# A change to a kernel

A Trainium2 kernel in raw Bass. Each change is traced through the code before it is run; then its result is given, and at the end why.

## The inputs

From the reference program:

~~~python
kernel_name = 'mk_seq_preln_d2_jaxref_r8_e9e58f'
~~~

The reference program's inputs, by name, type and shape:

~~~text
L0_attn_x: float32 [16, 256, 128]
L0_attn_Wq: float32 [128, 128]
L0_attn_bq: float32 [128]
L0_attn_Wk: float32 [128, 128]
L0_attn_bk: float32 [128]
L0_attn_Wv: float32 [128, 128]
L0_attn_bv: float32 [128]
L0_attn_Wg: float32 [128, 128]
L0_attn_bg: float32 [128]
L0_attn_Wo: float32 [128, 128]
L0_attn_bo: float32 [128]
L0_attn_gamma: float32 [128]
L0_attn_beta: float32 [128]
L0_ffn_gate_w: float32 [128, 64]
L0_ffn_gate_b: float32 [64]
L0_ffn_w1: float32 [64, 128, 512]
L0_ffn_b1: float32 [64, 512]
L0_ffn_w2: float32 [64, 512, 128]
L0_ffn_b2: float32 [64, 128]
L1_attn_W_kv_down: float32 [128, 128]
L1_attn_W_k_up: float32 [128, 128]
L1_attn_W_v_up: float32 [128, 128]
L1_attn_W_q: float32 [128, 128]
L1_attn_W_q_rope: float32 [128, 32]
L1_attn_W_k_rope: float32 [128, 32]
L1_attn_W_o: float32 [128, 128]
L1_ffn_Wr: float32 [8, 128]
L1_ffn_W1: float32 [8, 512, 128]
L1_ffn_W2: float32 [8, 128, 256]
~~~

## The kernel

This version passes the check below. Parts that the changes do not touch are left out, as marked.

~~~python
from contextlib import ExitStack
import numpy as np
import concourse.bass as bass
from concourse import mybir
ALU = mybir.AluOpType
ACT = mybir.ActivationFunctionType
AX = mybir.AxisListType
F32 = mybir.dt.float32
BF16 = mybir.dt.bfloat16
U32 = mybir.dt.uint32
U8 = mybir.dt.uint8
F16 = mybir.dt.float16
P = 128
B, T = 16, 256
NTOK = B * T
NT = NTOK // P
GT = 4
GN = GT * P
NG = NT // GT
# ... lines 20 to 25 left out
HB = P // 2
NB3 = 2 * P + 64
NCONST = 4
E0, K0, CAP, H0 = 64, 3, 64, 512
# ... lines 30 to 32 left out
NPAIR = E0 // 2
NH, HD, DR = 16, 8, 32
SCORE_SCALE = float(1.0 / np.sqrt(HD + DR))
ND = NH // 2
# ... lines 37 to 40 left out
KS = KM + 2
MASKED = -1e30
E1, K1, F1 = 8, 2, 256
REG = NTOK
ND1 = NTOK * K1 // P + E1
# ... lines 46 to 51 stand in the diff
UNITS = 2 * GB
F32R = mybir.dt.float32r
NROUND = E0 // RING
PX = P + 2
NPLACE = NTOK * K1
PAIRS = RING // 2
NQ = 4
class Chain:
    def __init__(self, eng, sem, group, n, base=0, first=0):
        self.eng, self.sem, self.base, self.n, self.k = eng, sem, group * n + base, n, first
    def __call__(self, ins):
        self.k += 1
        ins.then_inc(self.sem, 1)
        self.eng.wait_ge(self.sem, self.base + self.k)
    def end(self, last=None):
        last = self.n if last is None else last
        assert self.k == last, (self.k, last)
def after(g, n):
    return not isinstance(g, int) or g >= n
def within(g, n):
    return not isinstance(g, int) or g < n
class Group:
# ... lines 74 to 80 stand in the diff
            if there(k):
                stage(Group(j, p, k))
    full = lags // 2 + ahead
    for s in range(2 * full):
        step(s // 2, s % 2, lambda k: 0 <= s - k)
# ... lines 86 to 93 stand in the diff
    return g * (ND // 2) + (i - 3) // 2
def build(nc, x, first_w, first_b, w1, b1t, w2, b2, second_w, W1t, W2t, out, const, masks, rope):
    with ExitStack() as ctx:
        def sb(name, shape, dt=F32):
            return ctx.enter_context(nc.sbuf_tensor("sb_" + name, shape, dt))
# ... lines 99 to 103 left out
        rows1_in = nc.dram_tensor("rows1_in", [E1 * REG, PX], F32).ap()
        rows1_out = nc.dram_tensor("rows1_out", [NPLACE, P], F32).ap()
        pairbank = [ctx.enter_context(nc.psum_tensor(f"banks{i}", [P, 1024], F32)) for i in range(2)]
        bank = [pairbank[i // 2][:, i % 2 * 512:(i % 2 + 1) * 512] for i in range(4)]
        bank += [ctx.enter_context(nc.psum_tensor(f"bank{i}", [P, 512], F32)) for i in range(4, 8)]
        X = sb("X", [P, NT, P])
        cst = sb("cst", [P, 2 * P + E0 + ND1 + 3 * NT])
        iota_t = cst[:, 2 * P + E0:2 * P + E0 + ND1]
        iota128 = cst[:, 2 * P + E0 + ND1:2 * P + E0 + ND1 + NT]
        places, ids = (cst[:, 2 * P + E0 + ND1 + (1 + i) * NT:2 * P + E0 + ND1 + (2 + i) * NT] for i in range(2))
        ident = cst[:, 0:128]
# ... lines 115 to 117 left out
        ones = sb("ones", [P, P], BF16)
# ... lines 119 to 198 left out
        ones8 = sb("ones8", [P, E1])
# ... lines 200 to 202 left out
        gsum = sb("gsum", [P, NT])
# ... lines 204 to 223 left out
        xg = sb("xg", [P, 2, GT, PX])
# ... lines 225 to 231 left out
        ohp1 = sb("ohp1", [P, GT, K1, E1])
        M1 = sb("M1", [P, E1, GT + 1])
        M1b = sb("M1b", [P, E1, GT], BF16)
        before1 = sb("before1", [P, E1, GT + 1], BF16)
        within1 = sb("within1", [P, E1, GT + 1])
# ... lines 237 to 248 stand in the diff
        gw1 = sb("gw1", [P, NT, K1])
        xd = sb("xd", [P, NQ1, PX])
        dest = sb("dest", [P, LAP1], U32)
        xdT = sb("xdT", [P, 2, P])
        sg = sb("sg", [P, 2, F1])
        ac = sb("ac", [P, 2, F1])
        acT = sb("acT", [P, 2, F1])
        yd = sb("yd", [P, NQ1, P])
# ... lines 257 to 272 left out
        s_put = [sem("s_put0"), sem("s_put1")]
# ... lines 274 to 276 left out
        s_xs = [sem(f"s_xs{i}") for i in range(NQ)]
        s_xsTp, s_xsT, s_h, s_hs, s_hTp, s_hT, s_gT, s_yp, s_ys = (
            sem(n) for n in ("s_xsTp", "s_xsT", "s_h", "s_hs", "s_hTp", "s_hT", "s_gT", "s_yp", "s_ys"))
        s_yo = [sem(f"s_yo{i}") for i in range(NQ)]
        s_out = sem("s_out")
        s_w2c, s_pre = sem("s_w2c"), sem("s_pre")
        s_gexp, s_gsub = sem("s_gexp"), sem("s_gsub")
        s_gat = [sem("s_gat0"), sem("s_gat1")]
# ... lines 285 to 287 left out
        (s_xa, s_xaTp, s_xaT, s_foldp, s_fold, s_q1p, s_qh, s_ql, s_ropep, s_rt, s_kp, s_kh, s_kl, s_v1p, s_v1, s_rot, s_rh, s_rl,
         s_parts, s_max, s_maxr, s_ms, s_mTp, s_mT, s_st, s_exp, s_pv, s_raw, s_rawTp, s_norm,
         s_attTp, s_attT, s_wo1, s_x3, s_xg, s_xgTp, s_xgT, s_lg1, s_M1, s_pos1, s_row1) = (
            sem(n) for n in ("s_xa s_xaTp s_xaT s_foldp s_fold s_q1p s_qh s_ql s_ropep s_rt s_kp s_kh s_kl s_v1p s_v1 s_rot s_rh s_rl "
                             "s_parts s_max s_maxr s_ms s_mTp s_mT s_st s_exp s_pv s_raw s_rawTp s_norm "
                             "s_attTp s_attT s_wo1 s_x3 s_xg s_xgTp s_xgT s_lg1 s_M1 s_pos1 s_row1").split())
# ... lines 294 to 302 stand in the diff
        s_fin1, s_fin = s_name, s_oh
        s_tot, s_tiles = sem("s_tot"), sem("s_tiles")
        s_xmore, s_place, s_dest = (sem(n) for n in ("s_xmore", "s_place", "s_dest"))
        s_sg, s_ac, s_acTp = s_q, s_k, s_g
        s_acT, s_ydp, s_yd = (sem(n) for n in "s_acT s_ydp s_yd".split())
        s_choice, choice_from = s_w, 32 * NROUND
        s_scaled, ended = s_cross, NG
        s_zero1 = sem("s_zero1")
# ... lines 311 to 315 left out
        def stands_alone(eng):
            eng.sem_inc(s_step, 1)
# ... lines 318 to 320 left out
        def _(sp):
            sp.dma_start(X[:, 0:GT, :], x[0:GN, :].rearrange("(t p) d -> p t d", p=P)).then_inc(s_x, 16)
# ... lines 323 to 326 left out
            sp.dma_start(X[:, GT:NT, :], x[GN:NTOK, :].rearrange("(t p) d -> p t d", p=P)).then_inc(s_xmore, 16)
# ... lines 328 to 331 left out
            def weights(pair, i):
                e = pair * 2
                sp.dma_start(w1r[:, 2 * i:2 * i + 2, :], w1[bass.ds(e, 2)].rearrange("e d h -> d e h")).then_inc(s_w[i], 16)
                sp.dma_start(w2r[:, 2 * i:2 * i + 2].rearrange("p e c d -> p (e c) d"),
                             w2[bass.ds(e, 2)].rearrange("e (c p) d -> p (e c) d", p=P)).then_inc(s_w[i], 16)
            def store(pair, q):
                sp.wait_ge(s_ys, pair + 1)
                sp.dma_start(slots_out[bass.ds(pair * P, P), :], ys[:, q, :]).then_inc(s_yo[q], 16)
# ... lines 340 to 343 left out
            for a in range(8):
                sp.dma_start(z1[4 * a:4 * a + 4].rearrange("a p n -> p a n"), zrow[:].unsqueeze(1).broadcast_to([P, 4, 8 * PX])).then_inc(s_zero1, 16)
# ... lines 346 to 355 left out
            for q in range(NQ):
                sp.wait_ge(s_yo[q], 16 * (NPAIR // NQ))
# ... lines 358 to 368 left out
            def fill(grp, i, h):
# ... lines 370 to 373 left out
                if after(g, 1) or i >= RD:
                    sp.wait_ge(s_st, 4 * (g * ND + i - RD) + 2 + 2 * h)
# ... lines 376 to 379 left out
                if h == 0 and isinstance(g, int) and g == 1 and i == 4:
                    sp.dma_start(w1d[:], W1t.rearrange("p (e n) -> p e n", e=E1)).then_inc(s_w2c, 16)
# ... lines 382 to 385 left out
                return lambda grp: stage(grp, k, *args), lag
            slots_of = []
            for i in range(ND):
                slots_of += [on(i, 3, fill, 1), on(i, 4, fill, 0)]
# ... lines 390 to 399 stand in the diff
            def tile_after(t, q):
                sp.wait_ge(s_xsTp, NPAIR + t - NQ1 + 1)
                stands_alone(sp)
# ... lines 403 to 417 stand in the diff
                sp.wait_ge(s_put[q], put_from[q] + 16 * (ND1 // NQ1))
            for g in range(NG):
                sp.dma_start(choice[g].rearrange("p (t k) d -> p t (k d)", k=K1), rows_t[:, g * GT:(g + 1) * GT, :]
                             ).then_inc(s_choice[g], 16)
            for g in range(NG):
                sp.wait_ge(s_fin, ended + g + 1)
                sp.dma_start(out_t[:, g * GT:(g + 1) * GT, :], X[:, g * GT:(g + 1) * GT, :]).then_inc(s_out, 16)
            sp.wait_ge(s_out, 16 * NG)
        @block.gpsimd
        def _(pool):
# ... lines 428 to 431 left out
            def scale_shift(i, grp):
                g = grp.g
                mine = slice(None), bass.ds(g * GT, GT)
# ... lines 435 to 438 left out
                pool.tensor_tensor(shift, nm[:, i, :], scale, ALU.mult).then_inc(s_rs[i], 1)
            def beta(grp):
# ... lines 441 to 444 left out
                pool.tensor_tensor(xt, xt, beta_b.unsqueeze(1).broadcast_to([P, GT, P]), ALU.add).then_inc(s_beta, 1)
# ... lines 446 to 448 left out
            for p in range(2):
                pool.wait_ge(s_xfst[p], 16 * (NG // 2))
            for pair in range(NPAIR):
                q = pair % NQ
                if pair >= NQ:
                    pool.wait_ge(s_xsTp, pair - NQ + 1)
                pool.indirect_dma_start(
                    out=xs[:, q, :], out_offset=None, in_=xf_rows[:, :],
                    in_offset=bass.IndirectOffsetOnAxis(ap=sid[:, pair:pair + 1], axis=0),
                    bounds_check=NTOK - 1, oob_is_err=False).then_inc(s_tok[q], 16)
            for q in range(NQ):
                pool.wait_ge(s_yo[q], 16 * (NPAIR // NQ))
            def is_first(g):
                return isinstance(g, int) and g == 0
            def gather0(grp):
# ... lines 464 to 467 left out
                pool.tensor_copy(gidx[:, grp.par, :, 0:K0], gslot[:, bass.ds(grp.g * GT, GT), :]).then_inc(s_gidx, 1)
                pool.wait_ge(s_gidx, grp.g + 1)
                stands_alone(pool)
                for t in range(GT):
                    for k in range(K0):
                        pool.indirect_dma_start(
                            out=R[:, grp.par, t * K0 + k, :], out_offset=None, in_=slots_out[:, :],
                            in_offset=bass.IndirectOffsetOnAxis(ap=gidx[:, grp.par, t, k:k + 1], axis=0),
                            bounds_check=NSLOT0 - 1, oob_is_err=False).then_inc(s_gat[t // 2 if is_first(grp.g) else grp.par], 16)
            def power3(grp):
                if not is_first(grp.g):
                    scale_shift(3, grp)
            def power4(grp):
                g, p = grp.g, grp.par
                power(4, grp)
# ... lines 483 to 488 stand in the diff
                pool.wait_ge(s_place, g + 1)
# ... lines 490 to 510 stand in the diff
            def norm_in(grp):
                act.wait_ge(s_xnTp, grp.g + 1)
                act.activation(xnT[:], bank[0][:], ACT.Copy).then_inc(s_xnT, 1)
            def queries_keys(grp):
                g, p = grp.g, grp.par
# ... lines 516 to 519 left out
            def gate(grp):
                act.wait_ge(s_g, grp.g + 1)
                act.activation(G[:, grp.par], bank[1][:], ACT.Sigmoid, bias=bg_c).then_inc(s_ge, 1)
            def cross(grp):
                act.wait_ge(s_cross, grp.g + 1)
                act.activation(AXT[:], bank[4][:, 0:GB * P].rearrange("p (b n) -> p b n", b=GB), ACT.Copy).then_inc(s_axt, 1)
            def assembled(grp):
# ... lines 527 to 530 left out
                act.activation(AD[:, grp.par], bank[2][:], ACT.Copy).then_inc(s_ad, 1)
            def attended(grp):
                act.wait_ge(s_av, grp.g + 1)
                act.activation(OT[:], bank[3][:], ACT.Copy).then_inc(s_ot, 1)
            def state_values(grp):
# ... lines 536 to 539 left out
                act.activation(V[:, grp.par].rearrange("p t d -> p (t d)"), bank[3][:], ACT.Copy).then_inc(s_ve_, 1)
            def router_in0(grp):
                act.wait_ge(s_xfTp, grp.g + 1)
                act.activation(xfT[:], bank[7][:], ACT.Copy).then_inc(s_xfT, 1)
            def logits0(grp):
                act.wait_ge(s_lg, grp.g + 1)
                act.activation(lg[:].rearrange("p t e -> p (t e)"), bank[7][:, 0:GT * E0], ACT.Copy).then_inc(s_lgc, 1)
# ... lines 547 to 614 left out
            def norm1_in(grp):
                act.wait_ge(s_xaTp, grp.g + 1)
                act.activation(xaT[:], bank[2][:], ACT.Copy).then_inc(s_xaT, 1)
# ... lines 618 to 628 left out
            def upper(grp, side):
# ... lines 630 to 632 left out
                act.activation(qkh[:, side], bank[2][:], ACT.Copy).then_inc((s_qh, s_kh)[side], 1)
            def values_in(grp):
                act.wait_ge(s_v1p, grp.g + 1)
                act.activation(V1[:, grp.par, :, :, 0:HD], bank[2][:].rearrange("p (t h d) -> p t h d", t=GT, h=NH), ACT.Copy).then_inc(s_v1, 1)
            def shift_rows(grp, i):
                g, r = grp.g, i % RD
                act.wait_ge(s_mTp, g * ND + i + 1)
                if after(g, 1) or i >= 2:
                    act.wait_ge(s_shift[(i - 2) % RD], 32 * g + (16 * (1 + (i - 2) // RD) if i >= 2 else 0))
                act.activation(mT[:, i % 2, :], bank[7][0:16, 0:P], ACT.Copy).then_inc(s_mT, 1)
                act.wait_ge(s_mT, g * ND + i + 1)
                act.dma_start(SQ[KM:KS, 2 * r:2 * r + 2, :].bitcast(F32), mT[:, i % 2, :]).then_inc(s_shift[r], 16)
            def exponentials(grp, i, n):
                act.wait_ge(s_st, (grp.g * ND + i) * 4 + n + 1)
                act.activation(PT[:, i % 2, n, :], bank[4 + n % 2][:, P:512], ACT.Exp, scale=SCORE_SCALE).then_inc(s_exp, 1)
            def raw_out(grp, i):
                act.wait_ge(s_pv, grp.g * (ND // 2) + i // 2 + 1)
                act.activation(raw[:], bank[6][:], ACT.Copy).then_inc(s_raw, 1)
            def attended_in(grp):
                act.wait_ge(s_attTp, grp.g + 1)
                act.activation(attT[:], bank[3][:], ACT.Copy).then_inc(s_attT, 1)
            def router_in(grp):
                act.wait_ge(s_xgTp, grp.g + 1)
                act.activation(xgT[:], bank[3][:], ACT.Copy).then_inc(s_xgT, 1)
# ... lines 657 to 662 left out
            own, late = NOW - 1, NOW + 1
            early_on = {1: [(lambda grp: upper(grp, 0), own)], 3: [(lambda grp: upper(grp, 1), own)], 4: [(values_in, own)]}
            late_on = {0: [(norm1_in, own)], 1: [(attended_in, late)], 3: [(rope_upper, own)], 5: [(router_in, late)], 7: [(combined_norm, 1)]}
            slots_of = []
            for i in range(ND):
                k, lag = next_duo(i, 2)
                slots_of += [some(i, 0)] + early_on.get(i, []) + [some(i, 1)]
# ... lines 670 to 689 stand in the diff
                    if q + AHEAD < left:
# ... lines 691 to 707 stand in the diff
                    last = act.activation(scaled[g][:, t, :], choice[g][:, t * K1 + 1, :], ACT.Copy, scale=gw1[:, g * GT + t, 1:2])
                last.then_inc(s_scaled, 1)
        @block.vector
        def _(dve):
            dve.memset(mhalf[:], -0.5)
# ... lines 713 to 732 left out
            def moments(i, link):
# ... lines 734 to 739 left out
                dve.tensor_scalar(ve[:, i, :], mv[:, i, :, 1], EPS, None, ALU.add).then_inc(s_ve[i], 1)
# ... lines 741 to 985 left out
            def combined_moments(grp):
                moments(3, combined_links(grp, 1))
            def rotate(grp):
# ... lines 989 to 991 left out
            def rope_lower(grp):
# ... lines 993 to 995 left out
            def lower(grp, side):
                dve.wait_ge((s_qh, s_kh)[side], grp.g + 1)
                dve.tensor_tensor(qkl[:, side], bank[2][:], qkh[:, side].bitcast(F32), ALU.subtract).then_inc((s_ql, s_kl)[side], 1)
            def maxima(grp, i, n):
# ... lines 1000 to 1004 left out
                if n == UNITS - 1:
                    dve.wait_ge(s_maxr, u * UNITS + UNITS)
                    mm = m.rearrange("p h b c -> p (h b) c")
                    upper, lower = (ms[:, i % 2, 8 * j:8 * j + 8].rearrange("p (a c) -> p a c", c=2) for j in range(2))
                    dve.tensor_tensor(mm[:, :, 1], mm[:, :, 1], mm[:, :, 2], ALU.max).then_inc(s_ms, 1)
                    dve.wait_ge(s_ms, 3 * u + 1)
                    dve.tensor_scalar(upper, mm[:, :, 0:2], -1.0, None, ALU.mult).then_inc(s_ms, 1)
                    dve.wait_ge(s_ms, 3 * u + 2)
                    dve.scalar_tensor_tensor(lower, mm[:, :, 0:2], -1.0, upper.bitcast(F32), ALU.mult, ALU.subtract).then_inc(s_ms, 1)
            def divide(grp, m):
                g = grp.g
                n = g * (ND // 2) + m
                dve.wait_ge(s_rawTp, n + 1)
                if m == 0 and after(g, 1):
                    dve.wait_ge(s_attTp, g)
                v4 = bank[7][:].rearrange("p (c j b d) -> p c j b d", c=2, j=4, b=GB)
                dve.reciprocal(rec[:].rearrange("p c j b -> p (c j b)"), bank[7][:].rearrange("p (a d) -> p a d", d=32)[:, :, HD]).then_inc(s_norm, 1)
                dve.wait_ge(s_norm, 2 * n + 1)
                for c in range(2):
                    last = dve.tensor_tensor(
                        att[:, c::2, 4 * m * HD:4 * (m + 1) * HD].rearrange("p b (j d) -> p j b d", j=4),
                        v4[:, c, :, :, 0:HD], rec[:, c].unsqueeze(3).broadcast_to([P, 4, GB, HD]), ALU.mult)
                last.then_inc(s_norm, 1)
            def output_sums(grp):
# ... lines 1029 to 1033 left out
                dve.sem_inc(s_x3, 1)
                sums(4, link, xt)
                link.end(2)
            def output_moments(grp):
# ... lines 1038 to 1040 left out
            def output_norm(grp):
                g, p = grp.g, grp.par
                if after(g, 2):
                    dve.wait_ge(s_scat1[p], 16 * GT * K1 * grp.half)
                normalize(4, grp, X[:, bass.ds(g * GT, GT), :], xg[:, p, :, 0:P]).then_inc(s_xg, 1)
            def choose1(grp):
# ... lines 1047 to 1059 left out
            def count1(grp):
# ... lines 1061 to 1066 left out
                                       ixg.rearrange("p t k -> p (t k)").unsqueeze(2).broadcast_to([P, GT * K1, E1]), ALU.is_equal))
                oh_e = oh1[:].rearrange("p t k e -> p k e t")
                dve.tensor_tensor(M1b[:], oh_e[:, 0], oh_e[:, 1], ALU.add)
                link(dve.tensor_tensor(M1[:, :, 1:GT + 1], oh_e[:, 0], oh_e[:, 1], ALU.add))
                link(dve.tensor_tensor_scan(before1[:].rearrange("p e t -> p (e t)"), within1[:].rearrange("p e t -> p (e t)"),
# ... lines 1072 to 1077 stand in the diff
                ixg, posg = ixa[:, bass.ds(g * GT, GT), :], posa[:, bass.ds(g * GT, GT), :]
                dve.wait_ge(s_pos1, g + 1)
                dve.tensor_copy(M1[:, :, 0], before1[:, :, GT])
                link(dve.tensor_tensor(ohp1[:], oh1[:], bank[3][:, 256:256 + GT * E1].rearrange("p (e t) -> p t e", t=GT).unsqueeze(2)
                                       .broadcast_to([P, GT, K1, E1]), ALU.mult))
                link(dve.tensor_reduce(posg, ohp1[:], AX.X, ALU.add))
                if after(g, 2):
                    dve.wait_ge(s_scat1[p], 16 * GT * K1 * grp.half)
# ... lines 1086 to 1091 stand in the diff
                return lambda grp: maxima(grp, k, n), lag
            def division(i):
                return lambda grp: divide(grp, (i - 3) // 2 % (ND // 2)), NOW if i >= 3 else late
            def choices(k):
                def stage(grp):
                    if isinstance(grp.g, int) and grp.g == 1:
                        if k == K0 - 1:
                            combine(grp, 0, K0)
# ... lines 1100 to 1107 stand in the diff
            for i in range(ND):
                slots_of.append(unit(i, 2, 1))
# ... lines 1110 to 1145 stand in the diff
            def d_dest(t, q, lap):
                dve.wait_ge(s_xs[q % NQ1], 16 * (lap * (LAP1 // NQ1) + q // NQ1 + 1))
                if q >= LAP1 or not isinstance(lap, int) or lap:
                    dve.wait_ge(s_yd, t - LAP1 + NQ1 + 1)
                dve.scalar_tensor_tensor(dest[:, q % LAP1:q % LAP1 + 1], xd[:, q % NQ1, P + 1:PX], tl[:, 0, bass.ds(t, 1)],
                                         xd[:, q % NQ1, P:P + 1], ALU.not_equal, ALU.add).then_inc(s_dest, 1)
            def lap_of(lap, left=ND1):
                for q in range(LAP1):
                    t = lap * LAP1 + q
                    d_turn(t, q % 2)
                    if q + AHEAD < left:
# ... lines 1157 to 1170 stand in the diff
                    last = dve.scalar_tensor_tensor(X[:, g * GT + t, :], choice[g][:, t * K1, :], gw1[:, g * GT + t, 0:1],
                                                    X[:, g * GT + t, :], ALU.mult, ALU.add)
                last.then_inc(s_fin1, 1)
                dve.wait_ge(s_fin1, ended + g + 1)
                dve.wait_ge(s_scaled, ended + g + 1)
                xt = X[:, g * GT:(g + 1) * GT, :]
                dve.tensor_tensor(xt, xt, scaled[g], ALU.add).then_inc(s_fin, 1)
        @block.tensor
        def _(pe):
# ... lines 1180 to 1200 left out
            def state_values(grp):
# ... lines 1202 to 1206 left out
                for t in range(GT):
                    last = pe.matmul(bank[3][:, t * P:(t + 1) * P], xnT[:, t * P:(t + 1) * P], wv_sb[:], start=False, stop=True,
                                     skip_group_check=True)
# ... lines 1210 to 1213 left out
            def level(grp, lo, hi):
                g, p = grp.g, grp.par
                for lv in range(lo, hi):
# ... lines 1217 to 1230 left out
                    else:
                        for t in range(GT):
                            for h in range(2):
                                mine = slice(t * P + h * HB, t * P + (h + 1) * HB)
# ... lines 1235 to 1264 left out
            def output(grp):
                pe.wait_ge(s_ot, grp.g + 1)
                bias(bank[4][:], bo_r, GT, P)
                for t in range(GT):
                    last = pe.matmul(bank[4][:, t * P:(t + 1) * P], OT[:, t * P:(t + 1) * P], wo_sb[:], start=False, stop=True,
                                     skip_group_check=True)
# ... lines 1271 to 1279 left out
            def logits0(grp):
                pe.wait_ge(s_xfT, grp.g + 1)
                bias(bank[7][:, 0:GT * E0], gb_r, GT, E0)
                for t in range(GT):
                    last = pe.matmul(bank[7][:, t * E0:(t + 1) * E0], xfT[:, t * P:(t + 1) * P], gw_sb[:], start=False, stop=True,
                                     skip_group_check=True)
# ... lines 1286 to 1340 left out
            def ahead(lap, i, n):
# ... lines 1342 to 1393 left out
            def max_scores(grp, i, n):
# ... lines 1395 to 1406 left out
                pe.matmul(bank[b][:, P:3 * P], identb[:], maskq[:].rearrange("p a b -> p (a b)"), start=False, stop=True,
                          skip_group_check=True).then_inc(s_max, 1)
# ... lines 1409 to 1432 left out
            def values(grp, i):
                g, p = grp.g, grp.par
                pe.wait_ge(s_exp, (g * ND + i + 1) * 4)
                if i == 0:
                    pe.wait_ge(s_v1, g + 1)
                if i % 2 == 0 and (i or after(g, 1)):
                    pe.wait_ge(s_raw, g * (ND // 2) + i // 2)
                c0 = (i % 2) * T
                for n in range(4):
                    h, b = n // 2, n % 2
                    pe.matmul(bank[6][32 * n:32 * n + 32, c0:c0 + T], V1[:, p, 2 * b, 2 * i + h, :], PT[:, i % 2, n, P:3 * P],
                              start=True, stop=False, tile_position=(0, 32 * n), skip_group_check=True)
                for n in range(4):
                    h, b = n // 2, n % 2
                    last = pe.matmul(bank[6][32 * n:32 * n + 32, c0 + P:c0 + T], V1[:, p, 2 * b + 1, 2 * i + h, :], PT[:, i % 2, n, 0:P],
                              start=False, stop=True, tile_position=(0, 32 * n), skip_group_check=True)
                if i % 2:
                    last.then_inc(s_pv, 1)
            def turn_values(grp, m):
                g = grp.g
                n = g * (ND // 2) + m
                pe.wait_ge(s_raw, n + 1)
                pe.wait_ge(s_mT, g * ND + (2 * m + 5 if m < 2 or within(g, NG - 1) else ND))
                if m or after(g, 1):
                    pe.wait_ge(s_norm, 2 * n)
                for c in range(4):
                    at = (c % 2 * 2 + c // 2) * P
                    last = pe.transpose(bank[7][:, at:at + P], raw[:, c * P:(c + 1) * P], ident)
                last.then_inc(s_rawTp, 1)
            def attended_in(grp):
                g = grp.g
                pe.wait_ge(s_norm, 2 * (g + 1) * (ND // 2))
                if after(g, 1):
                    pe.wait_ge(s_row1, g)
# ... lines 1467 to 1469 left out
            def output1(grp):
# ... lines 1471 to 1474 left out
            def router_in(grp):
                g, p = grp.g, grp.par
                pe.wait_ge(s_xg, g + 1)
                pe.wait_ge(s_rl, g + 3 if within(g, NG - 2) else NG)
# ... lines 1479 to 1481 left out
            def logits1(grp):
# ... lines 1483 to 1485 left out
                last.then_inc(s_lg1, 1)
            def earlier1(grp):
                g = grp.g
                pe.wait_ge(s_M1, g + 1)
# ... lines 1490 to 1495 stand in the diff
            def on(i, n, stage, *args):
                k, lag = next_duo(i, n)
                return lambda grp: stage(grp, k, *args), lag
            def back(i):
# ... lines 1500 to 1505 left out
            slots_of = []
            for i in range(ND):
                slots_of += [on(i, 0, scores, 0), on(i, 2, max_scores, 1)]
                if i % 2:
                    slots_of.append(turned(i))
# ... lines 1511 to 1528 stand in the diff
                for c in range(2):
                    last = pe.transpose(bank[4 + p][:, c * P:(c + 1) * P], ac[:, p, c * P:(c + 1) * P], ident)
                last.then_inc(s_acTp, 1)
            def d_out(t, p, e, first):
                pe.wait_ge(s_acT, t + 1)
                if not first:
                    pe.wait_ge(s_yd, t - 1)
# ... lines 1536 to 1538 left out
                last.then_inc(s_ydp, 1)
            def expert(t):
                return pe.value_load(tli[0:1, 0, bass.ds(t, 1)], min_val=0, max_val=E1 - 1)
            def lap_of(lap, first=False, left=ND1):
                base = lap * LAP1
# ... lines 1544 to 1549 stand in the diff
                    if q + AHEAD + 1 < left:
                        d_in(t + AHEAD + 1, (q + AHEAD + 1) % NQ1, lap * (LAP1 // NQ1) + (q + AHEAD + 1) // NQ1)
# ... lines 1552 to 1564 stand in the diff
    cst = np.zeros((P, 2 * P + E0 + ND1 + 3 * NT), np.float32)
    cst[:, 0:P] = np.eye(P)
    cst[:, P:2 * P] = np.triu(np.ones((P, P)), 1)
    cst[:, 2 * P:2 * P + E0] = np.arange(E0)
    cst[:, 2 * P + E0:2 * P + E0 + ND1] = np.arange(ND1)
# ... lines 1570 to 1612 left out
~~~

## The check

Each version is built for the chip and then run in the instruction-level simulator with its race detector on. The run must end, and the outputs must be finite and agree with the reference within bounds. A version can fail by a data race, a semaphore race, a deadlock, NaN or inf, wrong values, a read of memory that it has not written, or a refusal by the build. The simulator fills memory that was never written with NaN and refuses most reads of bytes that still belong to an earlier tile.

## Change 1, to the kernel above

~~~diff
--- before.py
+++ after.py
@@ -46,6 +46,10 @@
 ND1 = (ND1 + 7) // 8 * 8
 LAP1 = 8
 NQ1 = 4
+EARLY = 40
+READY = 5
+AMONG = 32
+ROUTED = 11
 AHEAD = 2
 NOW = 3
 FILLS = 16 * 3
@@ -74,7 +78,7 @@
     def __init__(self, j, p, k):
         self.par, self.half = (p - k) % 2, j + (p - k) // 2
         self.g = self.half * 2 + self.par
-def steps(eng, stages, ahead=0):
+def steps(eng, stages, ahead=0, leave=0):
     lags = 1 + max(k for _, k in stages)
     def step(j, p, there):
         for stage, k in stages:
@@ -86,8 +90,10 @@
     with eng.Fori(full, NG // 2) as j:
         for p in range(2):
             step(j, p, lambda k: True)
-    for s in range(NG, NG + lags - 1):
+    for s in range(NG, NG + lags - 1 - leave):
         step(s // 2, s % 2, lambda k: s - k < NG)
+def counted(g):
+    return isinstance(g, int) and g in (READY, NG - 1)
 def next_duo(i, n):
     return ((i + n) % ND, NOW if i + n < ND else NOW - 1)
 def turned_pairs(g, i):
@@ -237,12 +243,15 @@
         srow1 = sb("srow1", [P, 2, GT, K1], U32)
         w1d = sb("w1d", [P, E1, 2 * F1])
         w2d = sb("w2d", [P, E1, 2, P])
+        counts = sb("counts", [P, 2, E1])
         ntile = sb("ntile", [P, E1])
+        used = sb("used", [P, E1])
+        more_used = sb("more_used", [P, E1])
         tend = sb("tend", [P, E1])
         tw = sb("tw", [P, E1])
         cmp1 = sb("cmp1", [P, E1, NT])
-        cmp2 = sb("cmp2", [P, ND1, E1])
-        cmp3 = sb("cmp3", [P, ND1, E1])
+        cmp2 = sb("cmp2", [P, EARLY, E1])
+        cmp3 = sb("cmp3", [P, EARLY, E1])
         tl = sb("tl", [P, 2, ND1])
         tli = sb("tli", [P, 2, ND1], mybir.dt.int32)
         gt1 = sb("gt1", [P, NT, K1])
@@ -294,9 +303,9 @@
         s_fill, fill_from = [[sem(f"s_fill{i}") for i in range(RD)], s_yo], [0, 16 * (NPAIR // NQ)]
         s_shift = [sem(f"s_shift{i}") for i in range(RD)]
         s_scat1 = [sem("s_scat1_0"), sem("s_scat1_1")]
-        s_put = s_put + s_scat1
-        s_tok, tok_end = s_gat + s_put[:2], 16 * (NPAIR // NQ)
-        put_from = [tok_end] * 2 + [16 * GT * K1 * (NG // 2)] * 2
+        s_tok, tok_end = s_gat + s_put, 16 * (NPAIR // NQ)
+        s_put = s_put + s_gat
+        put_from = [tok_end] * 2 + [tok_end + 16 * K0 * 2 + 16 * GT * K0 * (NG // 2 - 1 + p) for p in range(2)]
         c_C, c_R, c_Q = c_W, c_F, c_H
         from_C, from_R, from_Q = 6 * NG, 2 * NG, 12 * NG
         c_T = sem("c_T")
@@ -390,10 +399,6 @@
                 if i in (1, 3):
                     slots_of.append(((lambda side: lambda grp: write_parts(grp, side))(i // 2), NOW - 1))
             steps(sp, slots_of, 1)
-            for p in range(2):
-                sp.wait_ge(s_scat1[p], 16 * GT * K1 * (NG // 2))
-            sp.wait_ge(s_zero1, 16 * 8)
-            sp.wait_ge(s_tiles, 1)
             def tile_in(t, q):
                 row = sp.value_load(tli[0:1, 1, bass.ds(t, 1)], min_val=0, max_val=E1 * REG - P)
                 sp.dma_start(xd[:, q, :], rows1_in[bass.ds(row, P), :]).then_inc(s_xs[q], 16)
@@ -403,15 +408,21 @@
                 sp.wait_ge(s_dest, t - NQ1 + 1)
                 stands_alone(sp)
                 tile_in(t, q)
+            for p in range(2):
+                sp.wait_ge(s_scat1[p], 16 * GT * K1 * ((READY + 2 - p) // 2))
+            sp.wait_ge(s_zero1, 16 * 8)
+            sp.wait_ge(s_tiles, 1)
             for q in range(NQ1):
                 tile_in(q, q)
-            for t in range(NQ1, NQ1 + AHEAD):
-                tile_after(t, t % NQ1)
-            with sp.Fori(0, ND1 // NQ1 - 2) as lap:
+            with sp.Fori(1, EARLY // NQ1) as lap:
                 for q in range(NQ1):
-                    tile_after(lap * NQ1 + q + NQ1 + AHEAD, (q + AHEAD) % NQ1)
-            for t in range(ND1 - NQ1 + AHEAD, ND1):
-                tile_after(t, t % NQ1)
+                    tile_after(lap * NQ1 + q, q)
+            for p in range(2):
+                sp.wait_ge(s_scat1[p], 16 * GT * K1 * (NG // 2))
+            sp.wait_ge(s_tiles, 2)
+            with sp.Fori(EARLY // NQ1, ND1 // NQ1) as lap:
+                for q in range(NQ1):
+                    tile_after(lap * NQ1 + q, q)
             out_t = out.rearrange("(t p) d -> p t d", p=P)
             rows_t = rows1_out.rearrange("(t p k) d -> p t (k d)", p=P, k=K1)
             for q in range(NQ1):
@@ -483,6 +494,10 @@
                 if after(g, 2):
                     pool.wait_ge(s_scat1[p], 16 * GT * K1 * grp.half)
                 pool.tensor_copy(xg[:, p, :, P], places[:, bass.ds(g * GT, GT)]).then_inc(s_place, 1)
+            def scatter_rows(p, t, k):
+                pool.indirect_dma_start(
+                    out=rows1_in[:, :], out_offset=bass.IndirectOffsetOnAxis(ap=srow1[:, p, t, k:k + 1], axis=0),
+                    in_=xg[:, p, t, :], in_offset=None, bounds_check=E1 * REG - 1, oob_is_err=False).then_inc(s_scat1[p], 16)
             def scatter1(grp):
                 g, p = grp.g, grp.par
                 pool.wait_ge(s_row1, g + 1)
@@ -490,21 +505,28 @@
                 stands_alone(pool)
                 for t in range(GT):
                     for k in range(K1):
-                        pool.indirect_dma_start(
-                            out=rows1_in[:, :], out_offset=bass.IndirectOffsetOnAxis(ap=srow1[:, p, t, k:k + 1], axis=0),
-                            in_=xg[:, p, t, :], in_offset=None, bounds_check=E1 * REG - 1, oob_is_err=False,
-                        ).then_inc(s_scat1[p], 16)
+                        scatter_rows(p, t, k)
             pool.wait_ge(s_zero1, 16 * 8)
-            steps(pool, [(power4, NOW + 1), (gather0, 0), (power3, 1), (scatter1, NOW + 1)], 1)
-            with pool.Fori(0, ND1 // LAP1) as lap:
+            steps(pool, [(power4, NOW + 1), (gather0, 0), (power3, 1), (scatter1, NOW + 1)], 1, leave=1)
+            last = Group(NG // 2 - 1, 1, 0)
+            def tile_out(t, q):
+                pool.wait_ge(s_dest, t + 1)
+                pool.wait_ge(s_yd, t + 1)
+                stands_alone(pool)
+                pool.indirect_dma_start(
+                    out=rows1_out[:, :], out_offset=bass.IndirectOffsetOnAxis(ap=dest[:, q:q + 1], axis=0),
+                    in_=yd[:, q % NQ1, :], in_offset=None, bounds_check=NPLACE - 1, oob_is_err=False).then_inc(s_put[q % NQ1], 16)
+            power4(last)
+            for t in range(AMONG):
+                if 0 <= t - ROUTED < GT * K1:
+                    if t == ROUTED:
+                        pool.wait_ge(s_row1, NG)
+                        pool.wait_ge(s_place, NG)
+                    scatter_rows(last.par, (t - ROUTED) // K1, (t - ROUTED) % K1)
+                tile_out(t, t % LAP1)
+            with pool.Fori(AMONG // LAP1, ND1 // LAP1) as lap:
                 for q in range(LAP1):
-                    t = lap * LAP1 + q
-                    pool.wait_ge(s_dest, t + 1)
-                    pool.wait_ge(s_yd, t + 1)
-                    stands_alone(pool)
-                    pool.indirect_dma_start(
-                        out=rows1_out[:, :], out_offset=bass.IndirectOffsetOnAxis(ap=dest[:, q:q + 1], axis=0),
-                        in_=yd[:, q % NQ1, :], in_offset=None, bounds_check=NPLACE - 1, oob_is_err=False).then_inc(s_put[q % NQ1], 16)
+                    tile_out(lap * LAP1 + q, q)
         @block.scalar
         def _(act):
             act.wait_ge(s_const, 16 * NCONST)
@@ -670,20 +692,20 @@
                 if i % 2 == 0:
                     slots_of.append(of_pair(i))
                 slots_of += [some(i, 2)] + late_on.get(i, []) + [some(i, 3), (shifts(k), lag)]
-            steps(act, slots_of, 1)
-            act.wait_ge(s_gsub, 2)
-            act.activation(gt1[:], gw1[:], ACT.Exp).then_inc(s_gexp, 1)
+            steps(act, slots_of, 1, leave=1)
+            last = Group(NG // 2 - 1, 1, 0)
             def d_in(t, p):
                 act.wait_ge(s_xsTp, NPAIR + t + 1)
-                act.activation(xdT[:, p], bank[p][:, 0:P], ACT.Copy).then_inc(s_xsT, 1)
+                act.activation(xdT[:, p], bank[0][:, 0:P], ACT.Copy).then_inc(s_xsT, 1)
             def d_silu(t, p):
                 act.wait_ge(s_h, NPAIR + t + 1)
-                act.activation(sg[:, p], bank[2 + p][:, F1:2 * F1], ACT.Silu).then_inc(s_sg, 1)
+                act.activation(sg[:, p], bank[1 + p][:, F1:2 * F1], ACT.Silu).then_inc(s_sg, 1)
             def d_out(t, p, q, wait):
                 act.wait_ge(s_ydp, t + 1)
                 if wait is not None:
                     act.wait_ge(s_put[q], put_from[q] + 16 * wait)
                 act.activation(yd[:, q], bank[6 + p][:, 0:P], ACT.Copy).then_inc(s_yd, 1)
+            among = {0: attended_in, 7: router_in}
             def lap_of(lap, wait, left=ND1):
                 for q in range(NQ1):
                     t, p = lap * NQ1 + q, q % 2
@@ -691,17 +713,24 @@
                         d_silu(t + AHEAD, p)
                     if q + AHEAD + 1 < left:
                         d_in(t + AHEAD + 1, 1 - p)
+                    if isinstance(t, int) and t in among:
+                        among[t](last)
                     d_out(t, p, q, wait)
+            raw_out(last, ND - 1)
             d_in(0, 0)
             d_in(1, 1)
             d_silu(0, 0)
             d_in(2, 0)
             d_silu(1, 1)
             lap_of(0, None)
-            with act.Fori(1, ND1 // NQ1 - 1) as lap:
+            for lap in range(1, AMONG // NQ1):
+                lap_of(lap, lap)
+            with act.Fori(AMONG // NQ1, ND1 // NQ1 - 1) as lap:
                 lap_of(lap, lap)
             lap_of(ND1 // NQ1 - 1, ND1 // NQ1 - 1, left=NQ1)
-            act.wait_ge(s_tiles, 2)
+            act.wait_ge(s_gsub, 2)
+            act.activation(gt1[:], gw1[:], ACT.Exp).then_inc(s_gexp, 1)
+            act.wait_ge(s_tiles, 3)
             for g in range(NG):
                 act.wait_ge(s_choice[g], choice_from + 16)
                 for t in range(GT):
@@ -1072,6 +1101,7 @@
                                             M1[:].rearrange("p e t -> p (e t)"), 0.0, ALU.mult, ALU.add))
                 dve.sem_inc(s_M1, 1)
                 link.end(7)
+            tiles = Chain(dve, c_T, 0, 33, base=8)
             def place1(grp):
                 g, p = grp.g, grp.par
                 link = Chain(dve, c_Q, g, 10, base=from_Q, first=7)
@@ -1086,6 +1116,42 @@
                 link(dve.scalar_tensor_tensor(srow1[:, p], ixg, float(REG), posg, ALU.mult, ALU.add))
                 dve.sem_inc(s_row1, 1)
                 link.end()
+                if counted(g):
+                    tiles(dve.tensor_copy(counts[:, int(g > READY)], bank[3][:, 384:384 + E1]))
+            def first_tiles(grp):
+                if not (isinstance(grp.g, int) and grp.g == NG - 1):
+                    return
+                tiles(dve.tensor_scalar(counts[:, 0], counts[:, 0], 1.0 - P, None, ALU.add))
+                tiles(dve.tensor_tensor(cmp1[:], counts[:, 0].unsqueeze(2).broadcast_to([P, E1, NT]),
+                                        iota128.unsqueeze(1).broadcast_to([P, E1, NT]), ALU.is_gt))
+                tiles(dve.tensor_reduce(ntile[:], cmp1[:], AX.X, ALU.add))
+                tiles(dve.tensor_tensor_scan(tend[:], ones8[:], ntile[:], 0.0, ALU.mult, ALU.add))
+                dve.tensor_scalar(tw[:], ntile[:], -float(P), float(REG), ALU.mult, ALU.add)
+                tiles(dve.tensor_tensor(used[:], ntile[:], tend[:], ALU.subtract))
+                tiles(dve.tensor_scalar(used[:], used[:], float(EARLY), 0.0, ALU.add, ALU.max))
+                tiles(dve.tensor_tensor(used[:], used[:], ntile[:], ALU.min))
+                dve.memset(more_used[:, E1 - 1:E1], 0.0)
+                tiles(dve.tensor_tensor(more_used[:, 0:E1 - 1], used[:, 1:E1], used[:, 0:E1 - 1], ALU.subtract))
+            def list_tiles(n, t0):
+                mine = slice(t0, t0 + n)
+                tiles(dve.tensor_tensor(cmp2[:, 0:n], tend[:].unsqueeze(1).broadcast_to([P, n, E1]),
+                                        iota_t[:, 0:n].unsqueeze(2).broadcast_to([P, n, E1]), ALU.is_le))
+                tiles(dve.tensor_tensor(cmp3[:, 0:n], cmp2[:, 0:n], tw[:].unsqueeze(1).broadcast_to([P, n, E1]), ALU.mult))
+                dve.tensor_reduce(tl[:, 0, mine], cmp2[:, 0:n], AX.X, ALU.add)
+                tiles(dve.tensor_reduce(tl[:, 1, mine], cmp3[:, 0:n], AX.X, ALU.add))
+                tiles(dve.scalar_tensor_tensor(tl[:, 1, mine], iota_t[:, 0:n], float(P), tl[:, 1, mine], ALU.mult, ALU.add))
+            def name_tiles(n, t0):
+                mine = slice(t0, t0 + n)
+                tiles(dve.tensor_scalar(tl[:, 0, mine], tl[:, 0, mine], float(E1 - 1), None, ALU.min))
+                dve.tensor_copy(tli[:, 0, mine], tl[:, 0, mine])
+                tiles(dve.tensor_scalar(tli[:, 1, mine], tl[:, 1, mine], float(E1 * REG - P), None, ALU.min))
+                dve.sem_inc(s_tiles, 1)
+            def early_list(grp):
+                if isinstance(grp.g, int) and grp.g == NG - 1:
+                    list_tiles(EARLY, 0)
+            def early_names(grp):
+                if isinstance(grp.g, int) and grp.g == NG - 1:
+                    name_tiles(EARLY, 0)
             own, late = NOW - 1, NOW + 1
             def unit(i, ahead, n):
                 k, lag = next_duo(i, ahead)
@@ -1100,8 +1166,8 @@
                     else:
                         combine(grp, k, k + 1)
                 return stage, 1
-            amid = {1: [(lambda grp: lower(grp, 0), own)], 2: [(rotate, own)], 3: [(lambda grp: lower(grp, 1), own)], 4: [(rope_lower, own)],
-                    6: [(combined_moments, 1)], 7: [(count1, late)]}
+            amid = {0: [(first_tiles, NOW)], 5: [(early_list, NOW)], 1: [(lambda grp: lower(grp, 0), own)], 2: [(rotate, own)], 3: [(lambda grp: lower(grp, 1), own)], 4: [(rope_lower, own)],
+                    6: [(early_names, NOW), (combined_moments, 1)], 7: [(count1, late)]}
             behind = {0: [choices(0)], 1: [choices(1)], 2: [(output_sums, late)], 3: [(output_moments, late)], 4: [(output_norm, late)],
                       5: [choices(2), (combined_sums, 1)], 6: [(choose1, late)], 7: [(place1, late)]}
             slots_of = []
@@ -1110,36 +1176,28 @@
                 if i % 2:
                     slots_of.append(division(i))
                 slots_of += [unit(i, 2, 2)] + amid.get(i, []) + [unit(i, 2, 3)] + behind.get(i, []) + [unit(i, 3, 0)]
-            steps(dve, slots_of, 1)
-            link = Chain(dve, c_T, 0, 15, base=8)
-            link(dve.tensor_tensor(gw1[:], gt1[:], gt1[:, :, 0:1].broadcast_to([P, NT, K1]), ALU.subtract))
-            dve.sem_inc(s_gsub, 1)
-            dve.wait_ge(s_tot, 1)
-            link(dve.tensor_copy(ntile[:], bank[0][:, 0:E1]))
-            link(dve.tensor_tensor(cmp1[:], ntile[:].unsqueeze(2).broadcast_to([P, E1, NT]),
-                                   iota128.unsqueeze(1).broadcast_to([P, E1, NT]), ALU.is_gt))
-            link(dve.tensor_reduce(ntile[:], cmp1[:], AX.X, ALU.add))
-            link(dve.tensor_tensor_scan(tend[:], ones8[:], ntile[:], 0.0, ALU.mult, ALU.add))
-            link(dve.tensor_scalar(tw[:], ntile[:], -float(P), float(REG), ALU.mult, ALU.add))
-            link(dve.tensor_tensor(cmp2[:], tend[:].unsqueeze(1).broadcast_to([P, ND1, E1]),
-                                   iota_t.unsqueeze(2).broadcast_to([P, ND1, E1]), ALU.is_le))
-            link(dve.tensor_tensor(cmp3[:], cmp2[:], tw[:].unsqueeze(1).broadcast_to([P, ND1, E1]), ALU.mult))
-            dve.tensor_reduce(tl[:, 0], cmp2[:], AX.X, ALU.add)
-            link(dve.tensor_reduce(tl[:, 1], cmp3[:], AX.X, ALU.add))
-            link(dve.scalar_tensor_tensor(tl[:, 1], iota_t, float(P), tl[:, 1], ALU.mult, ALU.add))
-            link(dve.tensor_scalar(tl[:, 0], tl[:, 0], float(E1 - 1), None, ALU.min))
-            dve.tensor_copy(tli[:, 0], tl[:, 0])
-            link(dve.tensor_scalar(tli[:, 1], tl[:, 1], float(E1 * REG - P), None, ALU.min))
-            dve.sem_inc(s_tiles, 1)
-            dve.wait_ge(s_gexp, 2)
-            link(dve.tensor_tensor(gsum[:], gt1[:, :, 0], gt1[:, :, 1], ALU.add))
-            link(dve.reciprocal(gsum[:], gsum[:]))
-            link(dve.tensor_tensor(gw1[:], gt1[:], gsum[:].unsqueeze(2).broadcast_to([P, NT, K1]), ALU.mult))
-            dve.sem_inc(s_tiles, 1)
-            link.end()
+            steps(dve, slots_of, 1, leave=1)
+            last = Group(NG // 2 - 1, 1, 0)
+            def tiles_left(grp):
+                tiles(dve.tensor_tensor(cmp1[:], counts[:, 1].unsqueeze(2).broadcast_to([P, E1, NT]),
+                                        iota128.unsqueeze(1).broadcast_to([P, E1, NT]), ALU.is_gt))
+                tiles(dve.tensor_reduce(ntile[:], cmp1[:], AX.X, ALU.add))
+                tiles(dve.tensor_tensor(ntile[:], ntile[:], used[:], ALU.subtract))
+            def places_left(grp):
+                tiles(dve.tensor_tensor_scan(tend[:], ones8[:], ntile[:], 0.0, ALU.mult, ALU.add))
+                tiles(dve.tensor_tensor(tw[:], more_used[:], ntile[:], ALU.subtract))
+                tiles(dve.tensor_scalar(tw[:], tw[:], float(P), float(REG), ALU.mult, ALU.add))
+                dve.tensor_scalar(used[:, 0:1], used[:, 0:1], float(P), None, ALU.mult)
+            def late_list(grp):
+                list_tiles(ND1 - EARLY, EARLY)
+                tiles(dve.tensor_scalar(tl[:, 1, EARLY:], tl[:, 1, EARLY:], used[:, 0:1], None, ALU.add))
+            def late_names(grp):
+                name_tiles(ND1 - EARLY, EARLY)
+                tiles(dve.tensor_tensor(gw1[:], gt1[:], gt1[:, :, 0:1].broadcast_to([P, NT, K1]), ALU.subtract))
+                dve.sem_inc(s_gsub, 1)
             def d_act(t, p):
                 dve.wait_ge(s_sg, ended + t + 1)
-                dve.tensor_tensor(ac[:, p], bank[2 + p][:, 0:F1], sg[:, p], ALU.mult).then_inc(s_ac, 1)
+                dve.tensor_tensor(ac[:, p], bank[1 + p][:, 0:F1], sg[:, p], ALU.mult).then_inc(s_ac, 1)
             def d_turn(t, p):
                 dve.wait_ge(s_acTp, ended + t + 1)
                 dve.tensor_copy(acT[:, p], bank[4 + p][:, 0:F1]).then_inc(s_acT, 1)
@@ -1157,14 +1215,26 @@
                         d_act(t + AHEAD, q % 2)
                     if q + AHEAD + 1 < left:
                         d_dest(t + AHEAD + 1, q + AHEAD + 1, lap)
+                    if isinstance(t, int) and t in among:
+                        among[t](last)
+            among = {1: output_sums, 2: output_moments, 5: output_norm, 8: choose1, 9: count1, 10: place1, 11: tiles_left, 12: places_left,
+                     13: late_list, 14: late_names}
+            divide(last, ND // 2 - 1)
             for t in range(AHEAD + 1):
                 d_dest(t, t, 0)
             d_act(0, 0)
             d_act(1, 1)
-            lap_of(0)
-            with dve.Fori(1, ND1 // LAP1 - 1) as lap:
+            for lap in range(AMONG // LAP1):
+                lap_of(lap)
+            with dve.Fori(AMONG // LAP1, ND1 // LAP1 - 1) as lap:
                 lap_of(lap)
             lap_of(ND1 // LAP1 - 1, left=LAP1)
+            dve.wait_ge(s_gexp, 2)
+            tiles(dve.tensor_tensor(gsum[:], gt1[:, :, 0], gt1[:, :, 1], ALU.add))
+            tiles(dve.reciprocal(gsum[:], gsum[:]))
+            tiles(dve.tensor_tensor(gw1[:], gt1[:], gsum[:].unsqueeze(2).broadcast_to([P, NT, K1]), ALU.mult))
+            dve.sem_inc(s_tiles, 1)
+            tiles.end()
             for g in range(NG):
                 dve.wait_ge(s_choice[g], choice_from + 16)
                 for t in range(GT):
@@ -1490,6 +1560,8 @@
                 if after(g, 1):
                     pe.wait_ge(s_row1, g)
                 dst = bank[3][:, 256:256 + GT * E1]
+                if counted(g):
+                    pe.matmul(bank[3][:, 384:384 + E1], ones[:], before1[:, :, GT], start=True, stop=True, skip_group_check=True)
                 pe.matmul(dst, tri[:], M1b[:].rearrange("p e t -> p (e t)"), start=True, stop=False)
                 pe.matmul(dst, ones[:], before1[:, :, 0:GT], start=False, stop=True).then_inc(s_pos1, 1)
             own, late = NOW - 1, NOW + 1
@@ -1511,18 +1583,17 @@
                 slots_of += early_on.get(i, []) + [on(i, 0, scores, 1), on(i, 2, max_scores, 2), back(i), on(i, 2, max_scores, 3),
                                                    on(i, 0, scores, 2)] + late_on.get(i, [])
                 slots_of += [on(i, 0, scores, 3), on(i, 3, max_scores, 0), on(i, 2, turn_maxima)]
-            steps(pe, slots_of, 1)
-            pe.wait_ge(s_row1, NG)
-            pe.matmul(bank[0][:, 0:E1], ones[:], before1[:, :, GT], start=True, stop=True).then_inc(s_tot, 1)
+            steps(pe, slots_of, 1, leave=1)
+            last = Group(NG // 2 - 1, 1, 0)
             pe.wait_ge(s_w2c, 96)
             pe.wait_ge(s_tiles, 1)
             def d_in(t, q, lap):
-                p = q % 2
                 pe.wait_ge(s_xs[q], 16 * (lap + 1))
-                pe.transpose(bank[p][:, 0:P], xd[:, q, 0:P], ident).then_inc(s_xsTp, 1)
+                pe.wait_ge(s_xsT, NPAIR + lap * NQ1 + q)
+                pe.transpose(bank[0][:, 0:P], xd[:, q, 0:P], ident).then_inc(s_xsTp, 1)
             def d_hidden(t, p, e):
                 pe.wait_ge(s_xsT, NPAIR + t + 1)
-                pe.matmul(bank[2 + p][:], xdT[:, p], w1d[:, bass.ds(e, 1), :].rearrange("p o n -> p (o n)"), start=True, stop=True
+                pe.matmul(bank[1 + p][:], xdT[:, p], w1d[:, bass.ds(e, 1), :].rearrange("p o n -> p (o n)"), start=True, stop=True
                           ).then_inc(s_h, 1)
             def d_turn(t, p):
                 pe.wait_ge(s_ac, ended + t + 1)
@@ -1544,6 +1615,8 @@
                 experts = [expert(base + q) for q in range(AHEAD + 1)]
                 for q in range(LAP1):
                     t, p = base + q, q % 2
+                    if isinstance(t, int) and t in among:
+                        among[t](last)
                     d_turn(t, p)
                     if q + AHEAD < left:
                         d_hidden(t + AHEAD, p, experts[q + AHEAD])
@@ -1552,13 +1625,19 @@
                         if q + 1 < LAP1:
                             experts.append(expert(t + AHEAD + 1))
                     d_out(t, p, experts[q], first and q < 2)
+            among = {0: attended_in, 1: output1, 7: router_in, 8: logits1, 10: earlier1}
+            values(last, ND - 1)
             d_in(0, 0, 0)
             d_in(1, 1, 0)
             d_hidden(0, 0, expert(0))
+            turn_values(last, ND // 2 - 1)
             d_in(2, 2, 0)
             d_hidden(1, 1, expert(1))
             lap_of(0, first=True)
-            with pe.Fori(1, ND1 // LAP1 - 1) as lap:
+            for lap in range(1, AMONG // LAP1):
+                lap_of(lap)
+            pe.wait_ge(s_tiles, 2)
+            with pe.Fori(AMONG // LAP1, ND1 // LAP1 - 1) as lap:
                 lap_of(lap)
             lap_of(ND1 // LAP1 - 1, left=LAP1)
 def constants():
~~~

### Trace

1. The hunks, in order.
 - Constants EARLY=40, READY=5, AMONG=32, ROUTED=11. `steps` gains `leave`, and `counted` is new.
 - Buffers: `counts`, `used`, `more_used` are new; `cmp2`/`cmp3` shrink.
 - `s_put[2:4]` moves from `s_scat1` to `s_gat`, with new bases.
 - SP: tile loads split at t=40, with waits on partial `s_scat1` and on `s_tiles` 1, then 2.
 - Pool: last `power4`, with the last scatters placed among the `tile_out` calls.
 - ACT: bank 0 for transposes, banks 1/2 for hidden; last-group stages in `among`; Exp moved to the end.
 - DVE: chain `tiles` (33 links), an early and a late tile list, last-group stages in `among`.
 - PE: count matmul into bank 3 columns 384:392, banks 0/1/2, last-group stages in `among`.

2. Peeling. NG=8 and lags=5, so full=3: the prologue is s=0..5, the Fori covers s=6,7, and the epilogue with leave=1 is s=8,9,10. Lag-4 stages see g=4,5,6 there as ints. The dropped s=11 holds only lag 4 with g=7. The visible DVE lag-4 stages are divide m=3, output_sums, output_moments, output_norm, choose1, count1 and place1. All are called with `last`, in that order. Pool's power4 and scatter1 and ACT's raw_out, attended_in and router_in are also present. SP has maximum lag 3 and keeps all its steps.

3. Is `counted` true where needed? g=5 arrives at s=9 as an int, on both DVE and PE. `first_tiles` (lag 3, g=7) runs at s=10, after that copy. g=7 comes through `last`. The test holds.

4. Chain count: two count copies; first_tiles 8 (total 10); early list 4 and names 2 (16); tiles_left 3 (19); places_left 3 (22); late list 5 (27); late_names 3 (30); the tail 3 (33). `tiles.end()` holds. The 8 earlier increments of `c_T` are in lines left out; the removed chain used the literal base 8, unlike the per-group bases such as `6 * NG`. Whether they precede s=9 cannot be settled from the print.

5. Does PE overwrite bank 3 columns 384:392 before the count copy? `s_row1` is raised before the copy, so `wait_ge(s_row1, g)` alone does not cover it. attended_in(6) also waits `s_norm` 56, raised by divide(6,3) at s=10. DVE issues that only after the `tiles` wait has seen the copy complete, which closes g=5. For g=7 the tile loop uses banks 0,1,2,4,5,6,7, never 3. The count matmul with start=True precedes the position group, whose own start clears bits and not data (the Trainium skill, PSUM page).

6. Early list arithmetic. Six groups give 6144 rows. Subtracting 127 and comparing with 128j yields floor(count/128). The sum of floors is at least (6144-1016)/128=40.06, hence at least 41, so all 40 early tiles are full and `used` sums to 40. These rows were scattered by groups 0..5. SP waits 128*3 on both sems: (7-0)//2=3 and (7-1)//2=3. Group 6's increments cannot stand in for group 4's, because power4(6) waits for 384 first.

7. Late list. For expert e the row is 128j + 128*used_0 + sum of (REG + 128(used_{i+1}-used_i-ntile_i)) = e*REG + 128(used_e + j - tend_{e-1}), as required. `used[:, 0:1]` is scaled after its last unscaled reader, and chained operations stand before it is read as a scalar. Beyond the end, more_used[7]=0 gives a row >= 8*REG, clamped as before. Total tiles are at most 71 of 72.

8. Use of list entries. PE lap 3 reaches expert(34), below 40; `s_tiles` 2 is waited before lap 4, which reaches 42. SP waits 2 before t=40. DVE writes entries 40..71 at t=13,14 and reads them itself much later.

9. Semaphore bases. `s_gat[0]`: 128 tokens, 96 for half of group 0, 3*192 for groups 2,4,6. `s_gat[1]`: 128+96+4*192. The formula NG//2-1+p gives 3 and 4. All gathers land before DVE's combine of group 7, which precedes `s_dest`, which tile_out awaits. No mixed increments.

10. Single bank 0. `pe.wait_ge(s_xsT, NPAIR + lap*NQ1 + q)` makes transpose t wait for copy t-1. For t=1, ACT does raw_out and then d_in(0), so 33 is reached; t=2 needs 34, also before anything blocked. Maxima of group 7 finish on DVE before early_names at s=10, so PE's `s_tiles` wait frees banks 0 and 1. Hidden t+2 follows d_turn(t), which awaited `s_ac` for t, so banks 1/2 and sg are free.

11. Banks 4 to 7 at the join. values(last,7) waits every exponential, which frees 4/5. turn_values waits `s_raw`, which frees 6 before d_out(0). attended_in(last) at t=0 waits the last divide, which frees 7 before d_out(1). The bank of output1 stands in left-out lines; only a use of bank 2 would clash.

12. Deadlock trace. Pool blocks in power4(last) until DVE moments at t=2. DVE t=2 needs d_dest(5), whose SP load needs `s_dest` 2. ACT d_out(4) waits tile_out(0), which follows power4. output_norm at DVE t=5 then proceeds. PE router_in at 7, ACT router_in at 7 (after d_silu(9) and d_in(10), both issued by PE at 7), PE logits1 at 8, DVE choose1 at 8, count1 at 9, PE earlier1 at 10, DVE place1 at 10 and Pool scatter at 11 all go forward. Pool has issued tiles 0..10 by then, so ACT d_out(11) waits only on tile 7. The cycle suspected here does not exist.

13. Pool's last scatter lacks the `stands_alone` that scatter1 has after its waits. The token gather for pair 0 likewise follows two `s_xfst` waits directly. Both waits still precede all eight scatters on the queue.

14. Do scatters of groups 6,7 collide with SP reads of rows1_in? Positions are cumulative, so new rows lie past the early full tiles; the bytes differ. SP waits for all 512 before t=40. An address-exact detector sees nothing.

15. Tail. gw1 is subtracted at t=14 after choose1; Exp waits `s_gsub` 2, the normalization waits `s_gexp` 2, and ACT waits `s_tiles` 3. Space shrinks: 4608 bytes of cmp2/cmp3 become 2560, plus 128. Closure names `last` are reassigned only after the loops have been traced.

16. Weighing. No certain fault appears. The riskiest new access is the count copy out of bank 3 after `s_row1` has been raised, closed by attended_in's `s_norm` wait. Residual risk lies in output1's unseen bank, in `c_T`'s earlier users and in the overlapped rows1_in traffic. The forecast is a pass.

Verdict before the run: it passes the check (chance of passing: 77 in 100).

### Result

The version passed the check. It also gave the right result on a Trainium2 chip.

## Why change 1 passed

A near version deadlocked:

~~~text
DeadlockException: Deadlock detected!
simulate(): machine quiescent with 9 timeline(s) still parked — deadlock:
  Core 0: ACT waits for PL, PL waits for ACT.
  The program has branches, so an instruction said to be still to come may never run.
  Core 0: ACT is stuck at I-4105 (Activation, kernel.py:707): s_scat1_1 (Sem245) is 400 and must be >= 528. PL I-1949 (DMACopy, kernel.py:516) would add 16, but comes 2 instructions after I-1946, where PL is stuck; 16 more instructions would add to it.
[cut]
~~~

From that version to this one:

~~~diff
--- before.py
+++ after.py
@@ -304,7 +304,7 @@
         s_shift = [sem(f"s_shift{i}") for i in range(RD)]
         s_scat1 = [sem("s_scat1_0"), sem("s_scat1_1")]
-        s_put = s_put + s_scat1
-        s_tok, tok_end = s_gat + s_put[:2], 16 * (NPAIR // NQ)
-        put_from = [tok_end] * 2 + [16 * GT * K1 * (NG // 2)] * 2
+        s_tok, tok_end = s_gat + s_put, 16 * (NPAIR // NQ)
+        s_put = s_put + s_gat
+        put_from = [tok_end] * 2 + [tok_end + 16 * K0 * 2 + 16 * GT * K0 * (NG // 2 - 1 + p) for p in range(2)]
         c_C, c_R, c_Q = c_W, c_F, c_H
         from_C, from_R, from_Q = 6 * NG, 2 * NG, 12 * NG
~~~

The easiest place to break is ACT's `act.wait_ge(s_put[q], put_from[q] + 16 * wait)`, now that the last group's scatters sit between `tile_out` calls. A base is safe only if its increments are issued before the first tile output that depends on a wait counting them.

In the near version `s_put[3]` was `s_scat1_1`, with base 16·4·2·4 = 512. In lap 1, `d_out` of tile 7 needs 512 + 16 = 528. Groups 1, 3 and 5 gave 384 and the output of tile 3 gave 16. That makes the printed 400. The missing 128 are group 7's scatters, which Pool issues only from tile `ROUTED` = 11. Pool is likely stuck in `tile_out(7)` at `pool.wait_ge(s_yd, t + 1)`, which ACT's own `d_out` of tile 7 must raise. Each waits for the other, as the message says. Queue 2 escapes: its groups 0, 2, 4 and 6 were all scattered before.

`s_put = s_put + s_gat` removes the cycle. Pool issues every gather before the tile outputs. The bases are 128 + 96 + 3·192 = 800 and 128 + 96 + 4·192 = 992, so tile 7 needs 1008, reached by the outputs of tile 3 alone. The deciding rule comes from the code and the message: a wait may not count increments queued behind the waiter's own result.

The trace in hindsight. The forecast was right. Steps 9 and 12 decided it: step 9 recounts both gather bases, and step 12 follows Pool, ACT and DVE through the join and finds `d_out(11)` waiting only on tile 7.

Step 8 is false: "PE lap 3 reaches expert(34)". `experts.append` runs up to q = 6, so the last is expert(33), and lap 4 reaches expert(41), not 42. Its conclusion stands. Step 11's "only a use of bank 2 would clash" is too narrow: by step 5's own list the tile loop uses every bank but 3, and a use of bank 1, for instance, could overwrite tile 2's hidden values before DVE reads them.

Steps 4, 11 and 12 partly rest on left-out lines: the earlier users of `c_T`, the bank of `output1`, and the waits inside `power` and `output_moments`. Step 14's remark on the detector is a guess. The run shows no failure from these in the simulator, and the chip gave the right result in its run.

To carry over. When work is moved in between the iterations of a loop, recount every wait whose base includes that work's increments, and check that they are issued before the first iteration whose wait needs them.
